# A change to a kernel

A Trainium2 kernel in Tile for eight cores. Each change is traced through the code before it is run; then its result is given, and at the end why.

## The inputs

From the reference program:

~~~python
kernel_name = 'mk_perceiver_d1_seqx_r2_7561ce'
~~~

The reference program's inputs, by name, type and shape, before any split over the cores:

~~~text
x: bfloat16 [2, 128, 512]
ctx_1024: bfloat16 [2, 2048, 512]
L0_xattn_Wq: bfloat16 [512, 512]
L0_xattn_bq: bfloat16 [512]
L0_xattn_Wk: bfloat16 [512, 512]
L0_xattn_bk: bfloat16 [512]
L0_xattn_Wv: bfloat16 [512, 512]
L0_xattn_bv: bfloat16 [512]
L0_xattn_Wo: bfloat16 [512, 512]
L0_xattn_bo: bfloat16 [512]
L0_attn_W_Q: bfloat16 [512, 512]
L0_attn_W_K: bfloat16 [512, 512]
L0_attn_W_V: bfloat16 [512, 512]
L0_ffn_W_r: bfloat16 [512, 512]
L0_ffn_W_k: bfloat16 [512, 512]
L0_ffn_W_v: bfloat16 [512, 512]
L0_ffn_mu_r: bfloat16 [512]
L0_ffn_mu_k: bfloat16 [512]
~~~

## The kernel

This version passes the check below.

~~~python
import numpy as np
import ml_dtypes
import concourse.bass as bass
import concourse.tile as tile
from concourse import mybir
ALU = mybir.AluOpType
ACT = mybir.ActivationFunctionType
AX = mybir.AxisListType
ET = mybir.EngineType
BF = mybir.dt.bfloat16
F32 = mybir.dt.float32
I32 = mybir.dt.int32
RG = [list(range(8))]
SCALE = float(1.0 / np.sqrt(32.0))
EPS = 1e-5
SAFE = 36.0
TW = ("L0_attn_W_Q", "L0_attn_W_K", "L0_attn_W_V", "L0_ffn_W_r", "L0_ffn_W_k", "L0_ffn_W_v")
VECS = ("L0_xattn_bq", "L0_xattn_bk", "L0_xattn_bv", "L0_xattn_bo", "L0_ffn_mu_r", "L0_ffn_mu_k")
def input_shard_spec():
    spec = {w: (("core_a", "core_b", "hbm"), None) for w in TW[:3]}
    spec.update({w: (("core_b", "hbm"), "core_a") for w in TW[3:]})
    spec["ctx_1024"] = ("core_a", ("core_b", "hbm"), None)
    return spec
def _const_tables():
    n = np.arange(128)
    ident = (n[:, None] == n[None, :]).astype(np.float32)
    b, j, p8 = n // 32, (n // 8) % 4, n % 8
    perm = (n[:, None] == (j * 32 + b * 8 + p8)[None, :]).astype(np.float32)
    negm = np.where(n[:, None] % 8 == n[None, :] % 8, 0.0, -30000.0).astype(np.float32)
    blk = (n[:, None] // 32 == np.arange(4)[None, :]).astype(np.float32)
    sel = (n[:, None] // 64 * 16 + n[:, None] % 16 == np.arange(32)[None, :]).astype(np.float32)
    big = np.concatenate([ident, blk, sel, perm, negm], axis=1).astype(ml_dtypes.bfloat16)
    hal = np.ones((8, 128, 1), np.float32)
    hal[0] = 0.0
    return big, hal
def kernel(tc, ins, outs):
    nc = tc.nc
    out = outs[0]
    big_np, hal_np = _const_tables()
    c_big = nc.inline_tensor(big_np, name="c_big")
    c_hal = nc.inline_tensor(hal_np, name="c_hal")
    with (
        tc.sbuf_pool(name="sb", bufs=1) as sb,
        tc.psum_pool(name="ps", bufs=1) as ps,
        tc.manual_schedule(),
    ):
        def one(tag, name, dt=F32):
            return ps.tile([128, 512] if dt == F32 else [128, 1024], dt, name=name, tag=tag)
        def tl(shape, name, dt=BF, **kw):
            return sb.tile(shape, dt, name=name, **kw)
        junk = tl([128, 512], "junk")
        nc.vector.memset(junk[:], 0.0)
        xb = tl([128, 512], "xb")
        ctxT = tl([128, 4, 512], "ctxT")
        wq = tl([128, 4, 512], "wq")
        wk = tl([128, 4, 512], "wk")
        wv = tl([128, 4, 512], "wv")
        wo = tl([128, 4, 512], "wo")
        w6 = tl([128, 3, 4, 64], "w6")
        w6c = tl([128, 3, 4, 64], "w6c")
        csb = tl([128, 3, 64], "csb", F32)
        wrk = tl([128, 2, 2, 128], "wrk")
        w5 = tl([128, 5, 2, 128], "w5")
        veca = tl([8, 128], "veca")
        vecb = tl([12, 128], "vecb")
        ib = tl([128, 164], "ib")
        pn = tl([128, 256], "pn")
        hal = tl([128, 1], "hal", F32)
        xo = tl([32, 512], "xo")
        def w4(name, lo, hi):
            return ins[name].rearrange("(k p) f -> p k f", p=128)[:, :, lo:hi]
        for h in range(2):
            nc.sync.dma_start_transpose(
                out=ctxT[:, 2 * h : 2 * h + 2, :], in_=ins["ctx_1024"][0][:, 256 * h : 256 * h + 256]
            )
        pid_a = nc.scalar.partition_id()
        nc.scalar.dma_start(
            out=xb[:], in_=ins["x"][bass.ds(pid_a // 4, 1), :, :].rearrange("a q f -> q (a f)")
        )
        def vec_load(i, eng):
            dst = veca[4 * i : 4 * i + 4, :] if i < 2 else vecb[4 * i - 8 : 4 * i - 4, :]
            eng.dma_start(out=dst, in_=ins[VECS[i]].rearrange("(a f) -> a f", a=4))
        vec_load(1, nc.scalar)
        vec_load(0, nc.scalar)
        nc.scalar.preload_act_table_set("natural_log_exp_and_others")
        nc.gpsimd.dma_start(out=ib[:], in_=c_big[:, 0:164])
        nc.gpsimd.dma_start(out=wk[:, :, 0:256], in_=w4("L0_xattn_Wk", 0, 256))
        nc.gpsimd.dma_start(out=wq[:, :, 0:256], in_=w4("L0_xattn_Wq", 0, 256))
        nc.gpsimd.dma_start(out=wk[:, :, 256:512], in_=w4("L0_xattn_Wk", 256, 512))
        nc.gpsimd.dma_start(out=wq[:, :, 256:512], in_=w4("L0_xattn_Wq", 256, 512))
        nc.gpsimd.dma_start(out=wv[:], in_=w4("L0_xattn_Wv", 0, 512))
        for i in (2, 3):
            vec_load(i, nc.gpsimd)
        nc.gpsimd.dma_start(out=wo[:], in_=w4("L0_xattn_Wo", 0, 512))
        for i, w in enumerate(TW):
            nc.sync.dma_start_transpose(
                out=w6[:, i] if i < 3 else wrk[:, i - 3] if i < 5 else w5[:, 4], in_=ins[w][:, :]
            )
        pid_sp = nc.sync.partition_id()
        for i in range(2):
            nc.sync.dma_start(
                out=vecb[8 + 2 * i : 10 + 2 * i, :],
                in_=ins[VECS[4 + i]][bass.ds((pid_sp // 4) * 256, 256)].rearrange("(a f) -> a f", a=2),
            )
        nc.sync.dma_start(out=pn[:], in_=c_big[:, 164:420])
        for a in range(2):
            nc.sync.dma_start(out=xo[16 * a : 16 * a + 16, :], in_=ins["x"][a, bass.ds(pid_sp * 16, 16), :])
        nc.sync.dma_start(out=hal[:], in_=c_hal[bass.ds(pid_sp, 1), :, :].rearrange("a p f -> p (a f)"))
        ident = ib[:, 0:128]
        blk = ib[:, 128:132]
        sel = ib[:, 132:164]
        perm = pn[:, 0:128]
        negm = pn[:, 128:256]
        ones = tl([128, 128], "ones")
        onem = tl([128, 128], "onem")
        ism = tl([128, 32], "ism")
        nc.gpsimd.memset(ones[:], 1.0)
        nc.gpsimd.memset(onem[:], 1.0 / 512.0)
        epsc = tl([128, 1], "epsc", F32)
        nc.vector.memset(epsc[:], EPS)
        pid_v = nc.vector.partition_id()
        prev = (pid_v + 7) % 8
        wt = tl([128, 8, 3, 4, 64], "wt")
        wt1 = tl([128, 8, 10, 128], "wt1")
        rcv = tl([128, 2, 512], "rcv")
        hrc = tl([128, 8, 10], "hrc")
        fin = [tl([16, 8, 4, 128], "fin%d" % a) for a in range(2)]
        t = one("B0", "warm")
        for i in range(8):
            nc.tensor.matmul(t[:], lhsT=junk[:, 0:128], rhs=junk[:], start=True, stop=True)
        st = tl([128, 6], "st", F32)
        mv = tl([128, 2], "mv", F32)
        lv = tl([128, 1], "lv", F32)
        rs = tl([128, 1], "rs", F32)
        xn = tl([128, 512], "xn")
        vcol = tl([128, 20], "vcol", F32)
        bqs = tl([128, 4], "bqs", F32)
        bq, bk, bo = vcol[:, 0:4], vcol[:, 4:8], vcol[:, 12:16]
        kT = tl([128, 4, 512], "kT")
        qT = tl([128, 4, 128], "qT")
        qr = tl([128, 4, 128], "qr")
        qa = tl([128, 4, 128], "qa")
        xnT = tl([128, 4, 128], "xnT")
        kmx = tl([128, 4], "kmx", F32)
        kbl = tl([128, 4, 4], "kbl")
        viob = tl([128, 4], "viob")
        vjk = tl([128, 4, 4], "vjk")
        cnt = tl([128, 4], "cnt", F32)
        safe = tl([128, 4], "safe", F32)
        pts = [tl([128, 4, 4, 128], "pt%d" % g) for g in range(4)]
        v = tl([128, 3, 4, 4, 33], "v")
        v3 = tl([128, 4, 4, 2, 32], "v3")
        nc.gpsimd.memset(v3[:, :, :, 0, :], 1.0)
        nc.gpsimd.memset(v[:].rearrange("p g k j d -> p (g k j) d")[:, :, 32:33], 1.0)
        for j in range(4):
            nc.gpsimd.tensor_scalar(
                ism[32 * j : 32 * j + 32, :], ident[32 * j : 32 * j + 32, 32 * j : 32 * j + 32], 1.0 / 512.0, None, ALU.mult
            )
        snd = tl([128, 2, 2, 2, 128], "snd")
        hsnd = tl([128, 10], "hsnd")
        bvb = tl([128, 4], "bvb")
        mur, muk = vcol[:, 16:18], vcol[:, 18:20]
        pvt = {}
        kt_ = {}
        tbl = []
        qt_ = {}
        vt_ = {}
        sc = {}
        def kproj(m, lo=0, hi=4):
            if m not in kt_:
                kt_[m] = one(("S0", "S1", "S2", "B1")[m], "k%d" % m)
            for k in range(lo, hi):
                nc.tensor.matmul(
                    kt_[m][:],
                    lhsT=wk[:, k, m * 128 : (m + 1) * 128],
                    rhs=ctxT[:, k, :],
                    start=(k == 0),
                    stop=(k == 3),
                )
        def kevac(m, eng):
            if eng == "a":
                nc.scalar.activation(kT[:, m], kt_[m][:], ACT.Identity, bias=bk[:, m : m + 1])
            else:
                nc.vector.tensor_scalar(kT[:, m], kt_[m][:], bk[:, m : m + 1], None, ALU.add)
        def kmax(m):
            nc.vector.tensor_reduce(
                kmx[:, m : m + 1], kT[:, m], axis=AX.X, op=ALU.max, apply_absolute_value=True
            )
        def kblk(m):
            nc.vector.tensor_scalar(kbl[:, m], blk, kmx[:, m : m + 1], None, ALU.mult)
        def qproj(m):
            if m < 3:
                qt_[m] = one(("B2", "B1", "B2")[m], "q%d" % m)
            else:
                qt_[3] = qt_[2][:, 128:256]
            for k in range(4):
                nc.tensor.matmul(
                    qt_[m][:, 0:128],
                    lhsT=wq[:, k, m * 128 : (m + 1) * 128],
                    rhs=xnT[:, k, :],
                    start=(k == 0),
                    stop=(k == 3),
                )
        def qevac_a(m):
            nc.scalar.activation(qr[:, m], qt_[m][:, 0:128], ACT.Identity, bias=bqs[:, m : m + 1], scale=SCALE)
        def qevac2(m):
            nc.vector.scalar_tensor_tensor(
                qr[:, m : m + 2],
                qt_[m][:, 0:256].rearrange("p (m q) -> p m q", m=2),
                SCALE,
                bqs[:, m : m + 2].unsqueeze(2).to_broadcast([128, 2, 128]),
                ALU.mult,
                ALU.add,
            )
        def qabs_a(m):
            nc.scalar.activation(qa[:, m], qt_[m][:, 0:128], ACT.Abs, bias=bqs[:, m : m + 1], scale=SCALE)
        def qabs2(m, n=1):
            nc.vector.scalar_tensor_tensor(
                qa[:, m : m + n], qr[:, m : m + n], -1.0, qr[:, m : m + n], ALU.mult, ALU.max
            )
        def qgate(m, n=1):
            nc.vector.tensor_scalar(qT[:, m : m + n], qr[:, m : m + n], safe[:, m : m + 1], None, ALU.mult)
        def bound(g):
            nc.tensor.matmul(
                tb[:, 4 * g : 4 * g + 4], lhsT=qa[:, g, :], rhs=kbl[:, g, :], start=True, stop=True
            )
        def viol(g):
            nc.vector.tensor_scalar(
                vjk[:, g], tb[:, 4 * g : 4 * g + 4], SAFE, 0.0, ALU.is_gt, ALU.max, accum_out=viob[:, g : g + 1]
            )
        def gate(g):
            nc.tensor.matmul(tb[:, 16 + g : 17 + g], lhsT=ones[:], rhs=viob[:, g : g + 1], start=True, stop=True)
        def safeg(g):
            nc.vector.tensor_scalar(safe[:, g : g + 1], tb[:, 16 + g : 17 + g], 0.5, None, ALU.is_lt)
        def scores(g, lo=0, hi=4):
            if lo == 0:
                tags = (
                    ("S3", "S4", "S0", "S1"),
                    ("S2", "S3", "B2", "S4"),
                    ("S2", "S3", "B1", "B2"),
                    ("S2", "S3", "S0", "B0"),
                )[g]
                sc[g] = [one(tags[j], "s%d%d" % (g, j)) for j in range(4)]
            for kt in range(lo, hi):
                for j in range(4):
                    nc.tensor.matmul(
                        sc[g][j][:, kt * 128 : (kt + 1) * 128],
                        lhsT=kT[32 * j : 32 * j + 32, g, kt * 128 : (kt + 1) * 128],
                        rhs=(qT if g else qr)[32 * j : 32 * j + 32, g, :],
                        start=True,
                        stop=True,
                    )
        def expo(g, lo=0, hi=4):
            for j in range(lo, hi):
                nc.scalar.activation(
                    pts[g][:, j].rearrange("p k q -> p (k q)"),
                    sc[g][j][:],
                    ACT.Exp,
                    scale=1.0 if g else safe[:, 0:1],
                )
        def vproj(g, lo=0, hi=4):
            if lo == 0:
                vt_[g] = one(("S0", "S1", "S4", "S1")[g], "v%d" % g)
            for kt in range(lo, hi):
                for k in range(4):
                    nc.tensor.matmul(
                        vt_[g][:, kt * 128 : (kt + 1) * 128],
                        lhsT=ctxT[:, k, kt * 128 : (kt + 1) * 128],
                        rhs=wv[:, k, g * 128 : (g + 1) * 128],
                        start=(k == 0),
                        stop=(k == 3),
                    )
        def vevac(g, eng="v", lo=0, hi=4):
            (nc.vector.tensor_copy if eng == "v" else nc.scalar.copy)(
                v[:, g, lo:hi, :, 0:32] if g < 3 else v3[:, lo:hi, :, 1, :],
                vt_[g][:, lo * 128 : hi * 128].rearrange("p (k j d) -> p k j d", j=4, d=32),
            )
        def pvg(g):
            pvt[g] = one(("B1", "B2", "S4", "S2")[g], "pv%d" % g)
            n = 33 if g < 3 else 64
            for j in range(4):
                for kt in range(4):
                    nc.tensor.matmul(
                        pvt[g][:, n * j : n * j + n],
                        lhsT=pts[g][:, j, kt, :],
                        rhs=v[:, g, kt, j, :] if g < 3 else v3[:, kt, j].rearrange("p z d -> p (z d)"),
                        start=(kt == 0),
                        stop=(kt == 3),
                    )
        def oevac(g, eng):
            (nc.vector.tensor_copy if eng == "v" else nc.scalar.copy)(
                snd[:, g // 2, 1, g % 2, :].rearrange("p (j d) -> p j d", j=4),
                pvt[g][:, 0:132].rearrange("p (j e) -> p j e", e=33)[:, :, 0:32],
            )
        def zevac(g, eng):
            (nc.vector.tensor_copy if eng == "v" else nc.scalar.copy)(
                snd[:, g // 2, 0, g % 2, :].rearrange("p (j d) -> p j d", j=4),
                pvt[g][:, 0:132].rearrange("p (j e) -> p j e", e=33)[:, :, 32:33].to_broadcast([128, 4, 32]),
            )
        nc.vector.bn_stats(st[:], xb[:])
        nc.vector.bn_aggr(mv[:], st[:])
        nc.scalar.activation(lv[:], mv[:, 1:2], ACT.Ln, bias=epsc[:])
        nc.scalar.activation(rs[:], lv[:], ACT.Exp, scale=-0.5)
        kproj(0, 0, 2)
        kproj(1, 0, 1)
        kproj(0, 2, 4)
        nc.vector.tensor_scalar(xn[:], xb[:], mv[:, 0:1], rs[:], ALU.subtract, ALU.mult)
        t = one("B1", "pxt", BF)
        for k in range(4):
            nc.tensor.transpose(t[:, k * 128 : (k + 1) * 128], xn[:, k * 128 : (k + 1) * 128], ident)
        t_ = one("B0", "pveca", BF)
        nc.tensor.transpose(t_[:, 0:8], veca[:, :], ident[0:8, 0:8])
        nc.vector.tensor_copy(vcol[:, 0:8], t_[:, 0:8])
        kproj(1, 1, 4)
        nc.scalar.copy(xnT[:].rearrange("p a b -> p (a b)"), t[:, 0:512])
        kevac(0, "v")
        nc.vector.tensor_scalar(bqs[:], bq, SCALE, None, ALU.mult)
        kevac(1, "a")
        kmax(0)
        kblk(0)
        qproj(0)
        qproj(1)
        qevac_a(0)
        qabs_a(0)
        qevac_a(1)
        qabs_a(1)
        kmax(1)
        kproj(2)
        tb = one("B0", "tb")
        bound(0)
        viol(0)
        scores(0)
        kevac(2, "a")
        kblk(1)
        qproj(2)
        gate(0)
        safeg(0)
        expo(0)
        qproj(3)
        bound(1)
        viol(1)
        qevac2(2)
        kproj(3, 0, 2)
        gate(1)
        safeg(1)
        qgate(1)
        kproj(3, 2, 4)
        qabs2(2, 2)
        kmax(2)
        scores(1)
        for k in range(4):
            nc.tensor.matmul(
                tb[:, 64:256].rearrange("p (w d) -> p w d", w=3), lhsT=onem[:], rhs=w6[:, :, k, :], start=(k == 0), stop=(k == 3)
            )
        nc.scalar.copy(csb[:].rearrange("p w d -> p (w d)"), tb[:, 64:256])
        for w in range(3):
            nc.gpsimd.tensor_tensor(
                w6c[:, w], w6[:, w], csb[:, w].unsqueeze(1).to_broadcast([128, 4, 64]), ALU.subtract
            )
        expo(1, 0, 2)
        kblk(2)
        kevac(3, "v")
        vproj(0, 0, 2)
        bound(2)
        viol(2)
        vproj(0, 2, 4)
        kmax(3)
        vevac(0, "a")
        expo(1, 2, 4)
        gate(2)
        vproj(1, 0, 1)
        nc.tensor.matmul(tb[:, 32:44], lhsT=vecb[:], rhs=ident[0:12, 0:12], start=True, stop=True)
        safeg(2)
        nc.vector.tensor_copy(vcol[:, 8:20], tb[:, 32:44])
        kblk(3)
        qgate(2)
        vproj(1, 1, 4)
        bound(3)
        viol(3)
        scores(2)
        expo(2)
        vevac(1)
        gate(3)
        safeg(3)
        qgate(3)
        vproj(2)
        vevac(2)
        vproj(3, 0, 2)
        scores(3)
        expo(3)
        nc.vector.tensor_copy(bvb[:], vcol[:, 8:12])
        nc.vector.memset(hsnd[:, 9:10], 0.0)
        nc.vector.tensor_reduce(cnt[:, 0:1], safe[:, 0:4], axis=AX.X, op=ALU.min)
        nc.vector.tensor_scalar(hsnd[:, 8:9], cnt[:, 0:1], 0.5, None, ALU.is_lt)
        with tc.collective(
            replica_groups=RG, shared_outs=[wt[:], wt1[:], rcv[:], hrc[:], fin[0][:], fin[1][:]], sems=7
        ) as cc:
            s_w0, s_a0, s_a1, s_w1, s_h, s_f0, s_f1 = cc.sems
            def wbcast(h):
                dst, src = (wt, w6c) if h == 0 else (wt1, w5)
                flat = "p r w k d -> p r (w k d)" if h == 0 else "p r w d -> p r (w d)"
                dst = dst[:].rearrange(flat)
                inc = cc.remote_dma_broadcast_einops(
                    dst,
                    src[:].rearrange("p w k d -> p (w k d)"),
                    remote_sem=(s_w0, s_w1)[h],
                    repeat="R p f -> S p R f",
                )
                cc.wait_inc((s_w0, s_w1)[h], inc, acquire=[dst])
            wbcast(0)
            for i, mu in ((0, muk), (1, mur)):
                for kk in range(2):
                    nc.gpsimd.tensor_scalar(
                        w5[:, 2 * i, kk, :], wrk[:, 1 - i, kk, :], mu[:, kk : kk + 1], None, ALU.mult
                    )
                nc.gpsimd.tensor_tensor(w5[:, 2 * i + 1], wrk[:, 1 - i], w5[:, 2 * i], ALU.subtract)
            vproj(3, 2, 4)
            vevac(3)
            pvg(0)
            zevac(0, "v")
            oevac(0, "a")
            pvg(1)
            zevac(1, "v")
            oevac(1, "a")
            def pbcast(h):
                inc = cc.remote_dma_broadcast_einops(
                    rcv[:, h],
                    snd[:, h].rearrange("p z g f -> p (z g f)"),
                    remote_sem=(s_a0, s_a1)[h],
                    rearrange="R (S q) f -> S (R q) f",
                )
                cc.wait_inc((s_a0, s_a1)[h], inc, acquire=[rcv[:, h]])
            pbcast(0)
            pvg(2)
            zevac(2, "v")
            oevac(2, "v")
            def woT(k, m):
                return wo[:, k, m * 128 : (m + 1) * 128]
            pvg(3)
            nc.vector.tensor_copy(
                snd[:, 1, :, 1, :].rearrange("p z (j d) -> p z j d", j=4),
                pvt[3][:, 0:256].rearrange("p (j z d) -> p z j d", j=4, z=2),
            )
            def one(tag, name, dt=F32):
                tag = {"T": "S1", "P2": "S3", "P1": "S4", "B0": "B1", "B1": "B2", "X": "S2"}.get(tag, tag)
                return ps.tile([128, 512] if dt == F32 else [128, 1024], dt, name=name, tag=tag)
            pbcast(1)
            wbcast(1)
            def wtl(w):
                return lambda k, m: wt1[:, 4 * (k // 2) + m, 2 * w + k % 2, :]
            def mm44(dst, lhs, rhs, start, stop=True):
                for m in range(4):
                    for k in range(4):
                        nc.tensor.matmul(
                            dst[:, m * 32 : (m + 1) * 32],
                            lhsT=lhs(k, m),
                            rhs=rhs[:, k],
                            start=start and k == 0,
                            stop=stop and k == 3 and (start or m == 3),
                        )
            def qkv(dst, w):
                for k in range(4):
                    for j in range(4):
                        nc.tensor.matmul(
                            dst[32 * j : 32 * j + 32, w * 128 : (w + 1) * 128],
                            lhsT=x1b[:, k, :],
                            rhs=wt[:, j // 2 : 8 : 2, w, k, 32 * (j % 2) : 32 * (j % 2) + 32],
                            start=(k == 0),
                            stop=(k == 3),
                        )
            keep = one("S0", "keep")
            def spin(*cols):
                for n in cols:
                    nc.tensor.matmul(keep[:, 0:n], lhsT=junk[:, 0:128], rhs=junk[:, 0:n], start=True, stop=True)
            pbv = t = one("S1", "pbv")
            for m in range(4):
                for k in range(4):
                    nc.tensor.matmul(
                        t[:, m : m + 1], lhsT=woT(k, m), rhs=bvb[:, k : k + 1], start=(k == 0), stop=(k == 3)
                    )
            for k in range(4):
                nc.tensor.matmul(
                    t[:, 32 + k * 32 : 64 + k * 32],
                    lhsT=xo[:, k * 128 : (k + 1) * 128],
                    rhs=ident[0:32, 0:32],
                    start=True,
                    stop=True,
                )
            bsum = tl([128, 4], "bsum", F32)
            nc.vector.tensor_tensor(bsum[:], t[:, 0:4], bo, ALU.add)
            xpb = tl([128, 4, 32], "xpb", F32)
            nc.vector.tensor_tensor(
                xpb[:],
                pbv[:, 32:160].rearrange("p (a b) -> p a b", a=4),
                bsum[:].unsqueeze(2).to_broadcast([128, 4, 32]),
                ALU.add,
            )
            xhi = tl([128, 128], "xhi")
            xlo = tl([128, 128], "xlo")
            xpf = xpb[:].rearrange("p a b -> p (a b)")
            nc.vector.tensor_copy(xhi[:], xpf)
            nc.vector.tensor_tensor(xlo[:], xpf, xhi[:], ALU.subtract)
            atb = tl([128, 4, 32], "atb")
            lz = tl([128, 2, 64], "lz", F32)
            rz = tl([128, 2, 64], "rz", F32)
            ot_ = {}
            def merge(h):
                zt = one(("X", "P2")[h], "mz%d" % h)
                ot_[h] = one(("P1", "B0")[h], "mo%d" % h)
                for z, t in ((0, zt), (1, ot_[h])):
                    for g in range(2):
                        nc.tensor.matmul(
                            t[:, 32 * g : 32 * g + 32],
                            lhsT=rcv[:, h, (2 * z + g) * 128 : (2 * z + g + 1) * 128],
                            rhs=sel,
                            start=True,
                            stop=True,
                        )
                nc.scalar.activation(lz[:, h], zt[:, 0:64], ACT.Ln)
                nc.scalar.activation(rz[:, h], lz[:, h], ACT.Exp, scale=-1.0)
            def attn(h):
                nc.vector.tensor_tensor(
                    atb[:, 2 * h : 2 * h + 2].rearrange("p g q -> p (g q)"), ot_[h][:, 0:64], rz[:, h], ALU.mult
                )
            def wo2(h):
                for k in (2 * h, 2 * h + 1):
                    for m in range(4):
                        nc.tensor.matmul(
                            res[:, m * 32 : (m + 1) * 32],
                            lhsT=woT(k, m),
                            rhs=atb[:, k],
                            start=False,
                            stop=(k == 3 and m == 3),
                        )
            res_t = ps.tile([128, 512], F32, name="res", tag="B0")
            res = res_t[:, 0:128]
            spin(512)
            merge(0)
            attn(0)
            spin(512)
            for k in range(4):
                nc.tensor.matmul(
                    res[:, k * 32 : k * 32 + 32],
                    lhsT=xo[:, k * 128 : (k + 1) * 128],
                    rhs=ident[0:32, 0:32],
                    start=(k == 0),
                    stop=False,
                )
            merge(1)
            wo2(0)
            attn(1)
            spin(512, 512)
            wo2(1)
            spin(512, 256)
            x1b = tl([128, 4, 32], "x1b")
            nc.vector.tensor_tensor(
                x1b[:],
                res.rearrange("p (a b) -> p a b", a=4),
                bsum[:].unsqueeze(2).to_broadcast([128, 4, 32]),
                ALU.add,
            )
            res2_t = ps.tile([128, 512], F32, name="res2", tag="B0")
            res2 = res2_t[:, 0:128]
            tst = one("X", "pst")
            for k in range(4):
                for j in range(4):
                    nc.tensor.matmul(
                        tst[32 * j : 32 * j + 32, 0:32],
                        lhsT=x1b[:, k, :],
                        rhs=x1b[:, k, :],
                        start=(k == 0),
                        stop=(k == 3),
                    )
            tm1 = one("P1", "pm1")
            for k in range(4):
                for j in range(4):
                    nc.tensor.matmul(
                        tm1[32 * j : 32 * j + 32, 0:1],
                        lhsT=x1b[:, k, :],
                        rhs=onem[:, 0:1],
                        start=(k == 0),
                        stop=(k == 3),
                    )
            gj = tl([128, 32], "gj", F32)
            esq = tl([128, 1], "esq", F32)
            nc.vector.scalar_tensor_tensor(
                gj[:], tst[:, 0:32], 512.0 * EPS, ism[:], ALU.add, ALU.mult, accum_out=esq[:]
            )
            m2 = tl([128, 1], "m2", F32)
            lv1 = tl([128, 1], "lv1", F32)
            rs1 = tl([128, 1], "rs1", F32)
            nc.scalar.activation(m2[:], tm1[:, 0:1], ACT.Square)
            nc.scalar.activation(lv1[:], m2[:], ACT.Ln, scale=-1.0, bias=esq[:])
            nc.scalar.activation(rs1[:], lv1[:], ACT.Exp, scale=-0.5)
            tK = one("B0", "pK")
            tQ = one("P2", "pQ")
            tV = one("T", "pV")
            qkv(tK, 1)
            qkv(tQ, 0)
            krow = tl([128, 4, 32], "krow")
            nc.scalar.activation(krow[:].rearrange("p a b -> p (a b)"), tK[:, 128:256], ACT.Copy, scale=rs1[:])
            qcv = tQ[:, 0:128].rearrange("p (a b) -> p a b", a=4)
            qm = tl([128, 4], "qm", F32)
            nc.vector.tensor_reduce(qm[:], qcv, axis=AX.X, op=ALU.max)
            qs = tl([128, 4, 32], "qs", F32)
            nc.vector.tensor_tensor(qs[:], qcv, qm[:].unsqueeze(2).to_broadcast([128, 4, 32]), ALU.subtract)
            qe = tl([128, 4, 32], "qe")
            nc.scalar.activation(qe[:], qs[:], ACT.Exp, scale=rs1[:])
            tk = one("B0", "ptk")
            tvp = one("X", "ptv")
            for hq in range(4):
                for b in range(4):
                    nc.tensor.matmul(
                        tk[32 * b : 32 * b + 32, 32 * hq : 32 * hq + 32],
                        lhsT=krow[:, hq, :],
                        rhs=perm[:, 32 * b : 32 * b + 32],
                        start=True,
                        stop=True,
                    )
            qkv(tV, 2)
            nc.tensor.matmul(res2, lhsT=ident, rhs=xhi[:], start=True, stop=False)
            nc.tensor.matmul(res2, lhsT=ident, rhs=xlo[:], start=False, stop=False)
            mm44(res2, woT, atb, False, False)
            vrow = tl([128, 4, 32], "vrow")
            nc.scalar.activation(vrow[:].rearrange("p a b -> p (a b)"), tV[:, 256:384], ACT.Copy, scale=rs1[:])
            tkv = tk[:, 0:128].rearrange("p (h q) -> p h q", q=8)
            km = tl([128, 8], "km", F32)
            nc.vector.tensor_reduce(km[:], tkv.rearrange("p h q -> p q h"), axis=AX.X, op=ALU.max)
            ks = tl([128, 16, 8], "ks", F32)
            nc.vector.tensor_tensor(ks[:], tkv, km[:].unsqueeze(1).to_broadcast([128, 16, 8]), ALU.subtract)
            ke = tl([128, 16, 8], "ke")
            nc.scalar.activation(ke[:], ks[:], ACT.Exp)
            qsum = tl([128, 4], "qsum", F32)
            nc.vector.tensor_reduce(qsum[:], qe[:], axis=AX.X, op=ALU.add)
            qr_ = tl([128, 4], "qr_", F32)
            nc.vector.reciprocal(qr_[:], qsum[:])
            qn = tl([128, 4, 32], "qn")
            nc.vector.tensor_tensor(qn[:], qe[:], qr_[:].unsqueeze(2).to_broadcast([128, 4, 32]), ALU.mult)
            ksum = tl([128, 8], "ksum", F32)
            nc.vector.tensor_reduce(ksum[:], ke[:].rearrange("p h q -> p q h"), axis=AX.X, op=ALU.add)
            kr = tl([128, 8], "kr", F32)
            nc.vector.reciprocal(kr[:], ksum[:])
            for b in range(4):
                for hq in range(4):
                    nc.tensor.matmul(
                        tvp[32 * hq : 32 * hq + 32, 32 * b : 32 * b + 32],
                        lhsT=perm[:, 32 * b : 32 * b + 32],
                        rhs=vrow[:, hq, :],
                        start=True,
                        stop=True,
                    )
            vb = tl([128, 4, 32], "vb")
            nc.scalar.copy(vb[:].rearrange("p a b -> p (a b)"), tvp[:, 0:128])
            ta = [one("S%d" % i, "pa%d" % i) for i in (1, 3, 4, 2)]
            for b in range(3):
                nc.tensor.matmul(ta[b][:, 0:128], lhsT=ident, rhs=negm, start=True, stop=False)
            tq = one("B1", "ptq")
            for hq in range(4):
                for b in range(4):
                    nc.tensor.matmul(
                        tq[32 * b : 32 * b + 32, 32 * hq : 32 * hq + 32],
                        lhsT=qn[:, hq, :],
                        rhs=perm[:, 32 * b : 32 * b + 32],
                        start=True,
                        stop=True,
                    )
            nc.tensor.matmul(ta[3][:, 0:128], lhsT=ident, rhs=negm, start=True, stop=False)
            spin(512)
            qb = tl([128, 16, 8], "qb")
            nc.vector.tensor_tensor(
                qb[:],
                tq[:, 0:128].rearrange("p (h q) -> p h q", q=8),
                kr[:].unsqueeze(1).to_broadcast([128, 16, 8]),
                ALU.mult,
            )
            kef = ke[:].rearrange("p h q -> p (h q)")
            qbf = qb[:].rearrange("p h q -> p (h q)")
            for b in range(4):
                nc.tensor.matmul(
                    ta[b][:, 0:128],
                    lhsT=kef[32 * b : 32 * b + 32, :],
                    rhs=qbf[32 * b : 32 * b + 32, :],
                    start=False,
                    stop=True,
                )
            spin(512, 256)
            am = tl([128, 4, 128], "am")
            for b in range(4):
                if b % 2 == 0:
                    nc.vector.tensor_scalar(am[:, b], ta[b][:, 0:128], 0.0, None, ALU.max)
                else:
                    nc.scalar.activation(am[:, b], ta[b][:, 0:128], ACT.Relu)
            for n, b in enumerate((1, 0, 3, 2)):
                for j in range(4):
                    nc.tensor.matmul(
                        res2[32 * j : 32 * j + 32, :].rearrange("p (h b q) -> p b h q", h=4, b=4)[:, b],
                        lhsT=vb[:, b, :],
                        rhs=am[:, b].rearrange("p (h j q) -> p j h q", h=4, j=4)[:, j],
                        start=False,
                        stop=(n == 3),
                    )
            spin(512, 256)
            x2b = tl([128, 4, 32], "x2b")
            sq2 = tl([128, 4, 32], "sq2")
            nc.scalar.copy(
                x2b[:].rearrange("p k (q a) -> p k a q", a=2), res2.rearrange("p (k a q) -> p k a q", k=4, a=2)
            )
            nc.scalar.activation(
                sq2[:].rearrange("p k (q a) -> p k a q", a=2), res2.rearrange("p (k a q) -> p k a q", k=4, a=2), ACT.Square
            )
            tl2 = one("B0", "pl2")
            for o, src in ((0, x2b), (1, sq2)):
                for k in range(4):
                    nc.tensor.matmul(
                        tl2[:, 32 * o : 32 * o + 32],
                        lhsT=onem[:],
                        rhs=src[:, k, :],
                        start=(k == 0),
                        stop=(k == 3),
                    )
            tx = one("P2", "px2")
            for m in range(4):
                nc.tensor.matmul(
                    tx[32 * m : 32 * m + 32, 0:128], lhsT=x2b[:, m, :], rhs=ident, start=True, stop=True
                )
            x2r = tl([128, 128], "x2r")
            nc.vector.tensor_copy(x2r[:], tx[:, 0:128])
            tfk = [one("P1", "pfk0"), ps.tile([128, 512], F32, name="pfk1", tag="B0")]
            tfr = one("X", "pfr")
            for t in tfk:
                nc.tensor.matmul(t[:, 0:64], lhsT=ident, rhs=junk[:, 0:64], start=True, stop=False)
            spin(512, 512, 512, 512)
            msq = tl([128, 32], "msq", F32)
            nc.scalar.activation(msq[:], tl2[:, 0:32], ACT.Square)
            var2 = tl([128, 32], "var2", F32)
            nc.vector.tensor_tensor(var2[:], tl2[:, 32:64], msq[:], ALU.subtract)
            lv2 = tl([128, 32], "lv2", F32)
            rs2 = tl([128, 32], "rs2")
            nc.scalar.activation(lv2[:], var2[:], ACT.Ln, bias=epsc[:])
            nc.scalar.activation(rs2[:], lv2[:], ACT.Exp, scale=-0.5)
            nc.scalar.preload_act_table_set("sigmoid_and_others")
            xc = tl([128, 4, 32], "xc")
            nc.vector.tensor_tensor(
                xc[:], x2b[:], tl2[:, 0:32].unsqueeze(1).to_broadcast([128, 4, 32]), ALU.subtract
            )
            xs = tl([128, 4, 17, 2], "xs")
            xcv = xc[:].rearrange("p k (q a) -> p k q a", a=2)
            rsv = rs2[:].rearrange("p (q a) -> p q a", a=2)
            nc.vector.tensor_tensor(
                hsnd[:, 0:8].rearrange("p (k a) -> p k a", a=2),
                xcv[:, :, 15, :],
                rsv[:, 15, :].unsqueeze(1).to_broadcast([128, 4, 2]),
                ALU.mult,
            )
            inc_h = cc.remote_dma_broadcast_einops(hrc[:], hsnd[:], remote_sem=s_h, repeat="R p f -> S p R f")
            cc.wait_inc(s_h, inc_h, acquire=[hrc[:]])
            nc.vector.tensor_tensor(
                xs[:, :, 1:17, :], xcv, rsv.unsqueeze(1).to_broadcast([128, 4, 16, 2]), ALU.mult
            )
            def xsh(k, sh):
                return xs[:, k, sh : sh + 16, :].rearrange("p q a -> p (q a)")
            def kmix(h, w, sh):
                for n in range(2):
                    for k in range(4):
                        nc.tensor.matmul(
                            tfk[h][:, n * 32 : (n + 1) * 32],
                            lhsT=wtl(w)(k, 2 * h + n),
                            rhs=xsh(k, sh),
                            start=False,
                            stop=(sh == 0 and k == 3 and n == 1),
                        )
            def rmix(dst, w, lhs, first, last):
                for k in range(4):
                    for m in range(4):
                        nc.tensor.matmul(
                            dst[32 * m : 32 * m + 32, 0:128],
                            lhsT=lhs(k),
                            rhs=wtl(w)(k, m),
                            start=(first and k == 0),
                            stop=(last and k == 3),
                        )
            for h in range(2):
                kmix(h, 0, 1)
            rmix(tfr, 2, lambda k: xsh(k, 1), True, False)
            hv = hrc[:, bass.ds(prev, 1), 0:8].rearrange("p r (k a) -> p (r k) a", a=2)
            nc.vector.tensor_scalar(xs[:, :, 0, :], hv, hal[:], None, ALU.mult)
            for h in range(2):
                kmix(h, 1, 0)
            rmix(tfr, 3, lambda k: xsh(k, 0), False, True)
            ka = tl([128, 4, 32], "ka")
            krl = tl([128, 2, 64], "krl")
            for h in range(2):
                nc.scalar.activation(krl[:, h], tfk[h][:, 0:64], ACT.Relu)
                nc.vector.tensor_tensor(
                    ka[:, 2 * h : 2 * h + 2].rearrange("p a b -> p (a b)"), krl[:, h], krl[:, h], ALU.mult
                )
            rg = tl([128, 128], "rg", F32)
            nc.scalar.activation(rg[:], tfr[:, 0:128], ACT.Sigmoid)
            tv = one("T", "pfv")
            rmix(tv, 4, lambda k: ka[:, k, :], True, True)
            yt = tl([128, 128], "yt")
            yo = tl([128, 128], "yo")
            nc.vector.tensor_tensor(yt[:], tv[:, 0:128], rg[:], ALU.mult)
            nc.vector.tensor_tensor(yo[:], yt[:], x2r[:], ALU.add)
            for a, s_f in enumerate((s_f0, s_f1)):
                inc_f = cc.remote_dma_broadcast_einops(
                    fin[a][:], yo[a:128:2, :], remote_sem=s_f, repeat="R (m q) f -> S q R m f", sizes={"m": 4}
                )
                cc.wait_inc(s_f, inc_f, acquire=[fin[a][:]])
        for a in range(2):
            nc.sync.dma_start(
                out=out[a].rearrange("(r q) f -> q r f", q=16), in_=fin[a][:].rearrange("q r m f -> q r (m f)")
            )
~~~

## The check

Each version is built for the chip and then run in the instruction-level simulator with its race detector on. The run must end, and the outputs must be finite and agree with the reference within bounds. A version can fail by a data race, a semaphore race, a deadlock, NaN or inf, wrong values, a read of memory that it has not written, or a refusal by the build. The simulator fills memory that was never written with NaN and refuses most reads of bytes that still belong to an earlier tile. Tile gives a tile its slot at its first write; tiles of one tag take their slots in the order in which the code first writes them, while other ready work may be reordered; a deadlock over slots is found when the kernel is built.

## Change 1, to the kernel above

~~~diff
--- before.py
+++ after.py
@@ -59,6 +59,8 @@
         w6 = tl([128, 3, 4, 64], "w6")
         w6c = tl([128, 3, 4, 64], "w6c")
         csb = tl([128, 3, 64], "csb", F32)
+        w2 = tl([128, 3, 2, 64], "w2")
+        w1 = tl([128, 3, 64], "w1")
         wrk = tl([128, 2, 2, 128], "wrk")
         w5 = tl([128, 5, 2, 128], "w5")
         veca = tl([8, 128], "veca")
@@ -142,6 +144,7 @@
         qa = tl([128, 4, 128], "qa")
         xnT = tl([128, 4, 128], "xnT")
         kmx = tl([128, 4], "kmx", F32)
+        kmh = tl([128, 1], "kmh", F32)
         kbl = tl([128, 4, 4], "kbl")
         viob = tl([128, 4], "viob")
         vjk = tl([128, 4, 4], "vjk")
@@ -160,6 +163,9 @@
         hsnd = tl([128, 10], "hsnd")
         bvb = tl([128, 4], "bvb")
         mur, muk = vcol[:, 16:18], vcol[:, 18:20]
+        for w in range(3):
+            nc.gpsimd.tensor_tensor(w2[:, w], w6[:, w, 0:2], w6[:, w, 2:4], ALU.add)
+            nc.gpsimd.tensor_tensor(w1[:, w], w2[:, w, 0], w2[:, w, 1], ALU.add)
         pvt = {}
         kt_ = {}
         tbl = []
@@ -186,6 +192,13 @@
             nc.vector.tensor_reduce(
                 kmx[:, m : m + 1], kT[:, m], axis=AX.X, op=ALU.max, apply_absolute_value=True
             )
+        def kmax_half(m, h):
+            dst = kmx[:, m : m + 1] if h == 0 else kmh[:]
+            nc.vector.tensor_reduce(
+                dst, kT[:, m, 256 * h : 256 * h + 256], axis=AX.X, op=ALU.max, apply_absolute_value=True
+            )
+        def kmax_join(m):
+            nc.vector.tensor_tensor(kmx[:, m : m + 1], kmx[:, m : m + 1], kmh[:], ALU.max)
         def kblk(m):
             nc.vector.tensor_scalar(kbl[:, m], blk, kmx[:, m : m + 1], None, ALU.mult)
         def qproj(m):
@@ -215,7 +228,7 @@
         def qabs_a(m):
             nc.scalar.activation(qa[:, m], qt_[m][:, 0:128], ACT.Abs, bias=bqs[:, m : m + 1], scale=SCALE)
         def qabs2(m, n=1):
-            nc.vector.scalar_tensor_tensor(
+            nc.gpsimd.scalar_tensor_tensor(
                 qa[:, m : m + n], qr[:, m : m + n], -1.0, qr[:, m : m + n], ALU.mult, ALU.max
             )
         def qgate(m, n=1):
@@ -236,9 +249,9 @@
             if lo == 0:
                 tags = (
                     ("S3", "S4", "S0", "S1"),
-                    ("S2", "S3", "B2", "S4"),
-                    ("S2", "S3", "B1", "B2"),
-                    ("S2", "S3", "S0", "B0"),
+                    ("S2", "S4", "B2", "S0"),
+                    ("S2", "S4", "B1", "S3"),
+                    ("S2", "S4", "S0", "B0"),
                 )[g]
                 sc[g] = [one(tags[j], "s%d%d" % (g, j)) for j in range(4)]
             for kt in range(lo, hi):
@@ -260,7 +273,7 @@
                 )
         def vproj(g, lo=0, hi=4):
             if lo == 0:
-                vt_[g] = one(("S0", "S1", "S4", "S1")[g], "v%d" % g)
+                vt_[g] = one(("S3", "S1", "B2", "S1")[g], "v%d" % g)
             for kt in range(lo, hi):
                 for k in range(4):
                     nc.tensor.matmul(
@@ -276,7 +289,7 @@
                 vt_[g][:, lo * 128 : hi * 128].rearrange("p (k j d) -> p k j d", j=4, d=32),
             )
         def pvg(g):
-            pvt[g] = one(("B1", "B2", "S4", "S2")[g], "pv%d" % g)
+            pvt[g] = one(("B1", "S3", "B2", "S2")[g], "pv%d" % g)
             n = 33 if g < 3 else 64
             for j in range(4):
                 for kt in range(4):
@@ -324,59 +337,60 @@
         qabs_a(0)
         qevac_a(1)
         qabs_a(1)
-        kmax(1)
+        kmax_half(1, 0)
         kproj(2)
         tb = one("B0", "tb")
         bound(0)
         viol(0)
+        kmax_half(1, 1)
         scores(0)
+        gate(0)
+        safeg(0)
         kevac(2, "a")
+        kmax_join(1)
         kblk(1)
         qproj(2)
-        gate(0)
-        safeg(0)
         expo(0)
         qproj(3)
+        kmax(2)
         bound(1)
         viol(1)
         qevac2(2)
+        qabs2(2, 2)
         kproj(3, 0, 2)
         gate(1)
         safeg(1)
         qgate(1)
         kproj(3, 2, 4)
-        qabs2(2, 2)
-        kmax(2)
+        kblk(2)
+        kevac(3, "v")
+        vproj(0, 0, 3)
+        nc.tensor.matmul(
+            tb[:, 64:256], lhsT=onem[:], rhs=w1[:].rearrange("p w d -> p (w d)"), start=True, stop=True
+        )
         scores(1)
-        for k in range(4):
-            nc.tensor.matmul(
-                tb[:, 64:256].rearrange("p (w d) -> p w d", w=3), lhsT=onem[:], rhs=w6[:, :, k, :], start=(k == 0), stop=(k == 3)
-            )
         nc.scalar.copy(csb[:].rearrange("p w d -> p (w d)"), tb[:, 64:256])
         for w in range(3):
             nc.gpsimd.tensor_tensor(
                 w6c[:, w], w6[:, w], csb[:, w].unsqueeze(1).to_broadcast([128, 4, 64]), ALU.subtract
             )
         expo(1, 0, 2)
-        kblk(2)
-        kevac(3, "v")
-        vproj(0, 0, 2)
+        kmax(3)
         bound(2)
         viol(2)
-        vproj(0, 2, 4)
-        kmax(3)
+        vproj(0, 3, 4)
         vevac(0, "a")
         expo(1, 2, 4)
+        vproj(1, 0, 2)
         gate(2)
-        vproj(1, 0, 1)
-        nc.tensor.matmul(tb[:, 32:44], lhsT=vecb[:], rhs=ident[0:12, 0:12], start=True, stop=True)
+        kblk(3)
         safeg(2)
-        nc.vector.tensor_copy(vcol[:, 8:20], tb[:, 32:44])
-        kblk(3)
         qgate(2)
-        vproj(1, 1, 4)
+        vproj(1, 2, 4)
         bound(3)
         viol(3)
+        nc.tensor.matmul(tb[:, 32:44], lhsT=vecb[:], rhs=ident[0:12, 0:12], start=True, stop=True)
+        nc.vector.tensor_copy(vcol[:, 8:20], tb[:, 32:44])
         scores(2)
         expo(2)
         vevac(1)
@@ -385,13 +399,15 @@
         qgate(3)
         vproj(2)
         vevac(2)
-        vproj(3, 0, 2)
-        scores(3)
-        expo(3)
+        vproj(3, 0, 1)
         nc.vector.tensor_copy(bvb[:], vcol[:, 8:12])
         nc.vector.memset(hsnd[:, 9:10], 0.0)
         nc.vector.tensor_reduce(cnt[:, 0:1], safe[:, 0:4], axis=AX.X, op=ALU.min)
         nc.vector.tensor_scalar(hsnd[:, 8:9], cnt[:, 0:1], 0.5, None, ALU.is_lt)
+        scores(3)
+        expo(3)
+        vproj(3, 1, 4)
+        vevac(3)
         with tc.collective(
             replica_groups=RG, shared_outs=[wt[:], wt1[:], rcv[:], hrc[:], fin[0][:], fin[1][:]], sems=7
         ) as cc:
@@ -414,14 +430,12 @@
                         w5[:, 2 * i, kk, :], wrk[:, 1 - i, kk, :], mu[:, kk : kk + 1], None, ALU.mult
                     )
                 nc.gpsimd.tensor_tensor(w5[:, 2 * i + 1], wrk[:, 1 - i], w5[:, 2 * i], ALU.subtract)
-            vproj(3, 2, 4)
-            vevac(3)
             pvg(0)
             zevac(0, "v")
-            oevac(0, "a")
+            oevac(0, "v")
             pvg(1)
             zevac(1, "v")
-            oevac(1, "a")
+            oevac(1, "v")
             def pbcast(h):
                 inc = cc.remote_dma_broadcast_einops(
                     rcv[:, h],
@@ -534,10 +548,6 @@
                         )
             res_t = ps.tile([128, 512], F32, name="res", tag="B0")
             res = res_t[:, 0:128]
-            spin(512)
-            merge(0)
-            attn(0)
-            spin(512)
             for k in range(4):
                 nc.tensor.matmul(
                     res[:, k * 32 : k * 32 + 32],
@@ -546,6 +556,10 @@
                     start=(k == 0),
                     stop=False,
                 )
+            spin(512)
+            merge(0)
+            attn(0)
+            spin(512)
             merge(1)
             wo2(0)
             attn(1)
@@ -724,7 +738,6 @@
                     tx[32 * m : 32 * m + 32, 0:128], lhsT=x2b[:, m, :], rhs=ident, start=True, stop=True
                 )
             x2r = tl([128, 128], "x2r")
-            nc.vector.tensor_copy(x2r[:], tx[:, 0:128])
             tfk = [one("P1", "pfk0"), ps.tile([128, 512], F32, name="pfk1", tag="B0")]
             tfr = one("X", "pfr")
             for t in tfk:
@@ -743,6 +756,7 @@
             nc.vector.tensor_tensor(
                 xc[:], x2b[:], tl2[:, 0:32].unsqueeze(1).to_broadcast([128, 4, 32]), ALU.subtract
             )
+            nc.vector.tensor_copy(x2r[:], tx[:, 0:128])
             xs = tl([128, 4, 17, 2], "xs")
             xcv = xc[:].rearrange("p k (q a) -> p k q a", a=2)
             rsv = rs2[:].rearrange("p (q a) -> p q a", a=2)
~~~

### Trace

1. The diff, in order.
   - New SBUF tiles `w2` [128,3,2,64] and `w1` [128,3,64] (bf16), and `kmh` [128,1] (fp32).
   - Six GpSimd adds fold `w6` over k into `w2`, then `w1`.
   - New helpers `kmax_half` and `kmax_join` on `kmx` and `kmh`.
   - `qabs2` moves from Vector to GpSimd.
   - PSUM tags change for `scores(1..3)`, `vproj(0)`, `vproj(2)`, `pvg(1)` and `pvg(2)`.
   - The attention section is reordered, and the column mean becomes one matmul on `w1`.
   - `vproj(3)` is split 0:1 and 1:4, and its tail plus `vevac(3)` move before the collective.
   - `oevac(0)` and `oevac(1)` move to Vector.
   - The four starting matmuls into `res` move before `merge(0)`.
   - The copy `x2r` moves after `xc`.

2. GpSimd folds. `w2[:, w]` is [128,2,64], and so are `w6[:, w, 0:2]` and `w6[:, w, 2:4]`. `w1[:, w]` and `w2[:, w, 0]` are [128,64]. The producer of `w6` is the Sync transposes `out=w6[:, i] if i < 3`, written earlier, so the read has a writer. Could GpSimd stalling here block its loads? All its `dma_start` lines come earlier in its stream, and the Sync transposes need nothing from these adds. Every operand is in SBUF, as GpSimd requires.

3. Column mean. Previously four matmuls accumulated `onem.T @ w6[:, :, k, :]`, which is the sum over 512 rows divided by 512. Now `w1` holds the four-term sum per partition, and one matmul with `start=True, stop=True` yields the same mean over 192 columns. `w2` and `w1` are rounded to bf16, a relative error of about 2^-9 per entry that averages over 128 partitions before being subtracted as a small centring term. `csb` then reads `tb[:, 64:256]` as before. The effect is negligible against bf16 weights.

4. `qabs2` on GpSimd: `qa = max(-1.0*qr, qr)`. `qr` and `qa` are SBUF bf16 tiles with matching [128,2,128] views. `qevac2(2)` precedes it and writes `qr[:, 2:4]`; `bound(2)` and `bound(3)` come later. GpSimd has no PSUM operand here. Is `scalar_tensor_tensor` available on that engine? The Trainium skill does not say that it is refused; the cores run software kernels for elementwise work. A small uncertainty remains.

5. `kmax` in halves. `kmax_half(1,0)` writes `kmx[:,1:2]` over columns 0:256, and `kmax_half(1,1)` writes `kmh` over 256:512. `kmax_join(1)` takes the larger in place with equal shapes, before `kblk(1)`. `kT[:,1]` is filled by `kevac(1,"a")` earlier. `kmh` is used once, so no stale value can arise. For group 2: `kevac(2)`, `kmax(2)`, `kblk(2)`, `bound(2)`. For group 3: `kevac(3)`, `kmax(3)`, `kblk(3)`, `bound(3)`. Both orders hold.

6. PSUM slots through the first half; each new tile must come after the last reader of its tag's old tile.
   - `scores(0)`: S3, S4 are fresh; S0 and S1 held k0 and k1, drained by `kevac(0)` and `kevac(1)`.
   - `qproj(2)` on B2: q0 was read by `qevac_a(0)` and `qabs_a(0)`.
   - `kproj(3)` on B1: q1 was read by `qevac_a(1)` and `qabs_a(1)`.
   - `vproj(0,0,3)` on S3: s00 was read by `expo(0)`.
   - `scores(1)`: S2 held k2 (`kevac(2)`); S4 held s01 and S0 held s02 (`expo(0)`); B2 held q2/q3 (`qevac2(2)`).
   - `vproj(1)` on S1: s03 was read by `expo(0)`.

7. Does v0 stay intact across `scores(1)`? `vproj(0,3,4)` has `lo` = 3 and keeps `vt_[0]` on S3, which `scores(1)` no longer uses. `vevac(0,"a")` drains it.
   - `scores(2)`: S2 and S4 held s10 and s11 (`expo(1,0,2)`); B1 held k3 (`kevac(3)`); S3 held v0 (`vevac(0)`).
   - `vproj(2)` on B2: s12 was read by `expo(1,2,4)`.
   - `vproj(3,0,1)` on S1: v1 was read by `vevac(1)`.
   - `scores(3)`: S2 and S4 held s20 and s21 (`expo(2)`); S0 held s13 (`expo(1,2,4)`); B0 held `tb`.

8. Is any access to `tb` left after `scores(3)` takes B0? The reads are `viol`, `safeg` through group 3, the `csb` copy and the `vcol[:, 8:20]` copy, all written earlier. None follows. Within `tb`, each matmul is a one-instruction group, so a `start=True` that clears the bank's bits harms no open sum. Tile's bank tracking orders its writers against Vector and Scalar readers.

9. `pvg` and later tags.
   - pv0 on B1 follows s22; pv1 on S3 follows s23 (both `expo(2)`); pv2 on B2 follows v2 (`vevac(2)`); pv3 on S2 follows s30 (`expo(3)`).
   - After `one` is redefined: `keep` S0 follows s32; `pbv` S1 follows v3, drained by `vevac(3)`; mz0 S2 follows pv3, copied into `snd`; mo0 S4 follows s31; mz1 S3 follows pv1, drained by `zevac(1)` and `oevac(1)`; mo1 B1 follows pv0; `ptq` B2 follows pv2.
   Every wait points backward in the written order, so no cycle forms.

10. Split `vproj(3)`. Each kt column block runs k = 0..3 with its own start and stop, so 0:1 then 1:4 leaves no open group across `scores(3)`. `vevac(3)` fills `v3` before `pvg(3)`. `v3[..., 0, :]` retains its memset ones.

11. `res` moved. Its B0 slot follows s33, read by `expo(3)`. The first matmul has `start=True`, clearing the bank; the other three write disjoint columns whose bits are clear, so they overwrite. `wo2` then adds with `start=False`. Between them `spin`, `merge(0)` and `merge(1)` write S0, S2, S4, S3 and B1, never B0, so the open sum survives, as the Trainium skill's PSUM page on zero regions requires.

12. `x2r` moved. `tx` lies on S3. The tiles allocated between are on S4, B0 and S2, and `tv` later on S1, so S3 is not taken again. `yo` reads `x2r` at the end.

13. Gates: `gate(0)`, `safeg(0)` still precede `expo(0)`; `safeg(g)` precedes `qgate(g)` for 1, 2, 3; the `cnt` reduction follows `safeg(3)`. `vcol[:, 8:20]` is written before `bvb`, `mur`, `muk` and `bo` are read. `oevac` on Vector writes the same `snd` columns before `pbcast`. SBUF growth is about 1.2 KB.

14. Weighing: no definite fault appears. The riskiest new access is the S3 rotation s00, v0, s23, pv1, mz1, closed by `vevac(0, "a")` standing before `scores(2)` and `expo(2)` before `pvg(1)`. The remaining doubt is a build refusal of `nc.gpsimd.scalar_tensor_tensor`. The forecast is that the version passes.

Verdict before the run: it passes the check (chance of passing: 86 in 100).

### Result

The version was refused by the build.

~~~text
ValueError: I-313: Engine Pool is invalid for TensorScalarPtr instruction. Must be DVE. A scalar_tensor_tensor runs only on the Vector engine (DVE), and the compiler refuses the program. Use nc.vector.scalar_tensor_tensor
~~~

## Trying a fix

Step 4 named this doubt and step 14 kept it: I-313 refuses Engine Pool for TensorScalarPtr, which is `nc.gpsimd.scalar_tensor_tensor` in `qabs2`. The repair issues that call on Vector, the only engine allowed for it. The other new GpSimd lines are `tensor_tensor` adds; the passing kernel already used `tensor_tensor` on GpSimd, with `ALU.subtract`.

~~~diff
--- before.py
+++ after.py
@@ -229,5 +229,5 @@
             nc.scalar.activation(qa[:, m], qt_[m][:, 0:128], ACT.Abs, bias=bqs[:, m : m + 1], scale=SCALE)
         def qabs2(m, n=1):
-            nc.gpsimd.scalar_tensor_tensor(
+            nc.vector.scalar_tensor_tensor(
                 qa[:, m : m + n], qr[:, m : m + n], -1.0, qr[:, m : m + n], ALU.mult, ALU.max
             )
~~~

The passing kernel already ran this exact instruction on Vector. Its new place, directly after `qevac2(2)` on the same engine, still precedes `bound(2)` and `bound(3)`, and its operands stay in SBUF. No tile or slot is added. The refusal may have hidden a later fault in the PSUM rotation or the split `vproj(3)`, but a recount of the eight tags finds every earlier reader written before the new first write, so passing is likely. Chance of passing: 92 in 100.

The patched version passed the check.

The run confirms that issuing `qabs2` on Vector removes the refusal and that the rest of the change passes the check; the patched version was not run on a chip. The patch cures the fault for the check. It gives up one part of the change, the move of this work to GpSimd and its possible overlap with Vector. `qabs2` keeps its new place after `qevac2(2)`. No other place needs mending.

## Why change 1 failed

The build decides by instruction and engine: a `scalar_tensor_tensor` is legal on Vector alone. The rule comes from the refusal itself. It turns neither on the operands, which are bf16 SBUF tiles with equal views, nor on any order of events. Before the change `qabs2` was protected by its `nc.vector` prefix.

On a chip. The build refuses this version, so no program exists and nothing reaches a chip.

The trace in hindsight. Step 4 went wrong. It asked whether `scalar_tensor_tensor` is available on GpSimd and leaned on the remark that the cores run software kernels for elementwise work. That remark does not show that the engine accepts this instruction, so legality was assumed and not established. Step 14 did name this very instruction as the remaining doubt, yet called the S3 rotation the riskiest new access and forecast a pass.

The printed kernel gave a warning. Before the change every `scalar_tensor_tensor` in it is on `nc.vector`: `qevac2`, `qabs2` and the one that fills `gj`. GpSimd compute there uses only `memset`, `tensor_scalar` and `tensor_tensor`. The Trainium skill's page on the Vector engine names `scalar_tensor_tensor` where it treats Vector instructions with no wait between them. None of that proves a refusal, but this was the only new pairing of instruction and engine in the diff, so it deserved more weight than the slot rotation, which could be traced in full and which the patched version leaves as it was.

To carry over. When a change moves an instruction to another engine, check first that the build accepts that instruction there; operands in SBUF with matching shapes do not settle it. A `scalar_tensor_tensor` has to stay on `nc.vector`.
